# A change to a kernel

A Trainium2 kernel in raw Bass. Each change is traced through the code before it is run; then its result is given, and at the end why.

## The inputs

From the reference program:

~~~python
kernel_name = 'mk_perceiver_d1_seqx_r2_258c3a'
~~~

The reference program's inputs, by name, type and shape:

~~~text
x: float32 [16, 64, 512]
ctx_1024: float32 [16, 1601, 512]
mask_BxSxS2_ik1: int32 [16, 64, 1601]
L0_xattn_gamma: float32 [512]
L0_xattn_beta: float32 [512]
L0_attn_W_qkv: float32 [1536, 512]
L0_attn_W_out: float32 [512, 512]
L0_ffn_router_w: float32 [8, 512]
L0_ffn_expert_w1: float32 [8, 2048, 512]
L0_ffn_expert_w2: float32 [8, 512, 2048]
~~~

## The kernel

This version passes the check below. Parts that the changes do not touch are left out, as marked.

~~~python
from contextlib import ExitStack
import concourse.bass as bass
from concourse import mybir
ALU = mybir.AluOpType
ACT = mybir.ActivationFunctionType
AX = mybir.AxisListType
F32 = mybir.dt.float32
F32R = mybir.dt.float32r
I32 = mybir.dt.int32
P = 128
BATCH, SEQ, D = 16, 64, 512
T = 1601
TILES = BATCH * SEQ // P
KC = D // P
BLK = 512
CHUNKS = -(-T // P)
T_REST = T - (CHUNKS - 1) * P
NBLK = -(-T // BLK)
EXPERTS, FFN = 8, 2048
FB = FFN // BLK
FC = FFN // P
WB, WBLK = 2 * FB, KC * BLK
TOP_K = 2
TOKENS = TILES * P
SLOTS = (TOP_K * TOKENS + EXPERTS * (P - 1)) // P
ROOM = TOKENS // P + 1
PLACES = EXPERTS * ROOM
ROW = 16
WIDTHS = (288, 320, 288, 272, 256, 248, 240, 240)
MORE = 15
WIDEST = max(WIDTHS)
KINDS = WIDTHS + (P,)
LAG = 2
RING = 4
COUNT_AT = (5, 9, 13)
UP_BANKS = 3
TURN = 7
SCALE = float(D) ** -0.5
EPS = 1e-5
MASKED = -9000000000000000.0
LIMIT = 2.0 ** 53
HUGE = 3.0e38
GUESS = float(0x5F3759DF - 2 ** 31)
ROOT_SCALE = (1024.0 / 27.0) ** 2
C_ID, C_TRI, C_ONE, C_ME, C_SPARE, C_EXP = 0, P, 2 * P, 3 * P, 3 * P + 1, 3 * P + 2
C_ROOM = C_EXP + EXPERTS
C_SLOT = C_ROOM + EXPERTS
C_END = C_SLOT + SLOTS * EXPERTS
LOADED_TURNED = 3
PV_ORDER = [NBLK - 1] + list(range(NBLK - 1))
BANKS = 4
RESTS = 2
LAST = TILES - 1
def fill_order():
# ... lines 55 to 59 left out
    for n in range(KC):
        yield "wv", 0, n
    yield "qr", 0, 0
    for kind in ("xq", "rest0", "rest1"):
        yield kind, 1, 0
    for n in range(KC):
        yield "vo", 0, n
    for r in range(1, TILES):
        for n in range(NBLK):
            yield "p", r - 1, n
        for kind, t in (("logit", r - 3), ("xn", r - 2), ("qr", r), ("rank", r - 3), ("g", r - 2), ("s", r - 2),
                        ("u", r - 2), ("pt", r - 2), ("out", r - 2), ("xq", r + 1), ("rest0", r + 1),
                        ("rest1", r + 1), ("xr", r - 2)):
# ... lines 73 to 81 left out
FILLS = list(fill_order())
FILL = {key: i for i, key in enumerate(FILLS)}
def by_act(kind, t, n):
    if kind == "pt":
        return t == LAST - 1
    return n % 2 == 0 if kind in ("wq", "wk", "m") else kind not in ("vo", "out", "qr", "logit", "rank")
ACTS = [by_act(kind, t, n) for kind, t, n in FILLS]
def filled_at(kind, t, n=0):
    return FILL[kind, t, n] + 1
def copied_at(kind, t, n=0):
    i = FILL[kind, t, n]
    return ACTS[i], ACTS[:i + 1].count(ACTS[i])
def bank_at(kind, t, n=0):
    if kind == "wk":
        return n
    return NBLK + FILL[kind, t, n] % BANKS
def bank_before(kind, t, n=0):
    i = FILL[kind, t, n]
    return copied_at(*FILLS[i - BANKS]) if i >= BANKS else None
def scored_at(j, blk):
    return j * (NBLK - 1) + blk + 1
def summed_at(j, blk):
    return j * NBLK + PV_ORDER.index(blk) + 1
class Steps:
    def __init__(self, engine, semaphore):
        self.engine, self.semaphore, self.before, self.n = engine, semaphore, 0, 0
    def then_next(self, instruction):
        instruction.then_inc(self.semaphore, 1)
        self.n += 1
        self.engine.wait_ge(self.semaphore, self.before + self.n)
    def enter(self, turn, per_turn):
        self.start = self.before + self.n
        self.before, self.n, self.per_turn = turn * per_turn + self.start, 0, per_turn
    def leave(self, turns):
        assert self.n == self.per_turn, self.n
        self.before, self.n = self.start + turns * self.per_turn, 0
def tiles_in(width):
    return [(a, min(P, width - a)) for a in range(0, width, P)]
PER_CHUNK = [FC] * len(KINDS)
PER_BLOCK = [WB] * len(KINDS)
PER_WINDOW = [1] * len(KINDS)
PER_TILE = [len(tiles_in(width)) for width in KINDS]
PER_X = [KC] + PER_TILE[1:]
PER_THIRD = [[int(len(tiles_in(width)) > t) for width in KINDS] for t in range(3)]
PER_TURNED = [2 * int(width > 2 * P) for width in KINDS]
PER_TURNED_TILE = [len(tiles_in(width)) * int(width > 2 * P) for width in KINDS]
class Window:
    def __init__(self, kind, turn=None):
        self.kind, self.turn, self.width = kind, turn, KINDS[kind]
        self.tiles = tiles_in(self.width)
        self.turned = self.width > 2 * P
        self.par, self.ring = kind % 2, kind % 4
    def at(self, per_window, k=0):
        base = sum(per_window[:self.kind]) + k
        return base if self.turn is None else self.turn * per_window[self.kind] + base
STATIC = [Window(kind) for kind in range(EXPERTS)]
def block_due(w, c):
    if c % 2:
        return None
    if c < 8:
        return w, 4 + c // 2
    return (w + 1, c // 2 - 4) if w + 1 < EXPERTS else None
def yb_of(w, t):
    return (w.at(PER_TILE, t)) % 2 if w.turn is None else 0
def adds_before(w, half):
    if w.turn is None:
        return (w.at(PER_TILE) + 1 - half) // 2
    return STATIC_ADDS[half] + (w.turn if half == 0 else 0)
STATIC_ADDS = [(sum(PER_TILE[:EXPERTS]) + 1 - half) // 2 for half in range(2)]
def y_bank(w, t):
    return UP_BANKS + 2 * w.par + t
def y_free(w):
    same = [v for v in STATIC[:w.kind] if not v.turned and (w.turned or v.par == w.par)]
    return same[-1].at(PER_TILE, len(same[-1].tiles)) if same else 0
def build(nc, x, ctx_in, ctx_turned, mask, gamma, beta, w_qkv, w_out, w_router, w1, w2, consts, acc):
    tokens_x = nc.dram_tensor("tokens_x", (TOKENS + P, D), F32, kind="Internal").ap()
    slots_m = nc.dram_tensor("slots_m", (PLACES * P, ROW), F32, kind="Internal").ap()
    with ExitStack() as stack:
        def sb(name, shape, dt=F32):
            return stack.enter_context(nc.sbuf_tensor(name, shape, dt))
        def sem(name):
            return stack.enter_context(nc.semaphore(name))
# ... lines 164 to 170 left out
        with nc.sbuf_tensor("arena", [P, 45704], F32) as arena:
            pass
        with (nc.sbuf_tensor("before_raw", [P, 13312], F32), nc.sbuf_tensor("w_raw_a", [P, 6, WBLK], F32) as w_raw_a,
              nc.sbuf_tensor("w_raw_b", [P, 2, WBLK], F32) as w_raw_b):
            pass
        with (nc.sbuf_tensor("before_values", [P, 2048], F32), nc.sbuf_tensor("values_high", [P, KC, D], F32R) as values_high):
            pass
        with (nc.sbuf_tensor("before_low0", [P, 7680], F32), nc.sbuf_tensor("values_low0", [P, D], F32R) as values_low0):
            pass
        with (nc.sbuf_tensor("before_low1", [P, 40576], F32), nc.sbuf_tensor("values_low1", [P, D], F32R) as values_low1):
            pass
        with (nc.sbuf_tensor("before_low2", [P, 44680], F32), nc.sbuf_tensor("values_low2", [P, 2, D], F32R) as values_low2):
# ... lines 183 to 225 left out
        rw_sb = own_space[:, 2 * P:].rearrange("p (k e) -> p k e", k=KC)
        mask_sb = arena[:, 8192:8192 + T].bitcast(I32)
        bound = arena[:, 9793:9793 + T]
        prob = arena[:, 11394:11394 + T]
        prob_by_row = prob[:, 0:T - T_REST].rearrange("q (b p c) -> q b c p", p=P, c=BLK // P)
# ... lines 231 to 263 left out
        def rt(*dims):
            n = dims[0] * (dims[1] if len(dims) == 2 else 1)
            a = route[:, at[0]:at[0] + n]
            at[0] += n
            return a.rearrange("p (a b) -> p a b", a=dims[0]) if len(dims) == 2 else a
# ... lines 269 to 293 left out
        ps = stack.enter_context(nc.psum_tensor("ps", [P, 8 * BLK], F32))
        def bank(i, n=1):
            return ps[:, i * BLK:(i + n) * BLK]
        x_in, x1_in, x2_in = sem("x_in"), sem("x1_in"), sem("x2_in")
        x_later_in = [sem(f"x_later_in{i}") for i in range(2)]
        id_in, cst_in, gb_in = sem("id_in"), sem("cst_in"), sem("gb_in")
        wq_in, wk_in = [[sem(f"{name}_in{k}") for k in range(KC)] for name in ("wq", "wk")]
        vo_high, xn_high, xn_split = sem("vo_high"), sem("xn_high"), sem("xn_split")
        wv_in, wo_in, rw_in = sem("wv_in"), sem("wo_in"), sem("rw_in")
        ctx_here = [sem(f"ctx_here{b}") for b in range(NBLK - 1)]
        ctx_last_here = [sem(f"ctx_last_here{b}") for b in range(NBLK - 1)]
        ctxT_here = [sem(f"ctxT_here{b}") for b in range(NBLK - 1)]
        rest_here = [sem(f"rest_here{i}") for i in range(RESTS)]
        mask_in = sem("mask_in")
        v_own, p_own = sem("v_own"), sem("p_own")
        xq_ready = sem("xq_ready")
        filled = sem("filled")
        copied = {True: sem("copied_by_act"), False: sem("copied_by_dve")}
        scored = sem("scored")
        bound_ready = sem("bound_ready")
        masked = sem("masked")
        negtop_ready = sem("negtop_ready")
        exp_done = sem("exp_done")
        pv_block = sem("pv_block")
        att_read = sem("att_read")
        res1 = sem("res1")
        row_counted = sem("row_counted")
        table_set, zero_out, zeros_set, spare_out = sem("table_set"), sem("zero_out"), sem("zeros_set"), sem("spare_out")
        biased = sem("biased")
        pr_clear = sem("pr_clear")
        xn_ready = sem("xn_ready")
        top_ready = sem("top_ready")
        xn2_ready = sem("xn2_ready")
        picked, ratio_set, ratio_ready = sem("picked"), sem("ratio_set"), sem("ratio_ready")
        gates_ready = sem("gates_ready")
        pos_ready = sem("pos_ready")
        sent, acc_set = sem("sent"), sem("acc_set")
        count_done = sem("count_done")
        places_free = sem("places_free")
        x_out = [sem(f"x_out{i}") for i in range(2)]
        order_ready, more_ready = sem("order_ready"), sem("more_ready")
        row_steps = sem("row_steps")
        m_here = sem("m_here")
        places_listed, early_here, hot_ready = sem("places_listed"), sem("early_here"), sem("hot_ready")
        x_here = [sem(f"x_here{t}") for t in range(3)]
        raw_here = [sem(f"raw_here{j}") for j in range(WB)]
        w_high_ready, w_ready = sem("w_high_ready"), sem("w_ready")
        x_turned, x_high_ready, x_ready = sem("x_turned"), sem("x_high_ready"), sem("x_ready")
        up_done, gelu_done = sem("up_done"), sem("gelu_done")
        h_high_ready, h_ready = sem("h_high_ready"), sem("h_ready")
        down_done, first_tile_done = sem("down_done"), sem("first_tile_done")
        yT_by_act, yT_by_dve = sem("yT_by_act"), sem("yT_by_dve")
        y_turned, y_ready = sem("y_turned"), sem("y_ready")
        added = [sem(f"added{half}") for half in range(2)]
        block = stack.enter_context(nc.Block())
        def in_use(eng):
            return eng.value_load(used[0:1, :], min_val=0, max_val=MORE)
        def load_block(eng, e, j):
            w, n = (w2, j // 2) if j % 2 else (w1, j // 2)
            eng.dma_start(w_raw[j], w[bass.ds(e, 1), :, n * WBLK:(n + 1) * WBLK].rearrange("o p n -> p (o n)")
                          ).then_inc(raw_here[j], 16)
        def wait_past(eng, semaphore, value):
            if not isinstance(value, int) or value > 0:
                eng.wait_ge(semaphore, value)
        def tile_of(j):
            return res[:, j * D:(j + 1) * D]
        def runs(j):
            return 0 <= j < TILES
        def carry_waits(dve):
            dve.memset(small[:, 20:21], 0.0)
        def carry_pool_waits(pool, own, column=22):
            if not isinstance(own.before, int) or own.before + own.n >= 1:
                pool.wait_ge(own.semaphore, own.before + own.n)
            pool.tensor_tensor(small[:, column:column + 1], small[:, 21:22], small[:, 21:22], ALU.add
                               ).then_inc(own.semaphore, 1)
            own.n += 1
        def wait_copied(eng, kind, t, n=0):
            act, count = copied_at(kind, t, n)
            eng.wait_ge(copied[act], count)
        @block.sync
        def _(sp):
            def load_ctx(p, blk):
                if p == LAST:
                    sp.wait_ge(scored, scored_at(LAST, blk))
                elif p >= 1:
                    sp.wait_ge(pv_block, summed_at(p - 1, blk))
                for b in range(2):
                    sp.dma_start((ctxb_last if p == LAST else ctxb)[blk][:, b, :, :],
                                 ctx_in[2 * p + b, blk * BLK:(blk + 1) * BLK, :].rearrange("(p c) d -> p c d", p=P)
                                 ).then_inc((ctx_last_here if p == LAST else ctx_here)[blk], 16)
            def load_rest(p):
                for b in range(2):
                    sp.dma_start(rest[p % RESTS][0:T_REST, b, :], ctx_in[2 * p + b, (CHUNKS - 1) * P:T, :]
                                 ).then_inc(rest_here[p % RESTS], 16)
            def load_turned(p, blk):
                if p >= 1:
                    sp.wait_ge(scored, scored_at(p - 1, blk))
                for b in range(2):
                    sp.dma_start(ctxT[blk][:, b, :, :], ctx_turned[2 * p + b, :, LOADED_TURNED - 1 - blk, :, :]
                                 ).then_inc(ctxT_here[blk], 16)
            def load_mask(p):
                if p >= 1:
                    sp.wait_ge(bound_ready, p)
                sp.dma_start(mask_sb, mask[p * P:(p + 1) * P, :]).then_inc(mask_in, 16)
            def store_sum(t):
                act, count = copied_at("out", t)
                sp.wait_ge(copied[act], count)
                sp.dma_start(acc[t * P:(t + 1) * P, :], tile_of(t)).then_inc(acc_set, 16)
            def store_token(t):
                sp.wait_ge(xn2_ready, t + 1)
                sp.dma_start(tokens_x[t * P:(t + 1) * P, :], xr[t % 2]).then_inc(x_out[t % 2], 16)
# ... lines 405 to 427 left out
            for r in range(1, TILES):
                if runs(r + 1):
                    for blk in range(NBLK - 1):
                        load_turned(r + 1, blk)
                if runs(r + 2):
                    sp.dma_start(tile_of(r + 2), x[(r + 2) * P:(r + 3) * P, :]).then_inc(x_later_in[r % 2], 16)
                for blk in range(NBLK - 1):
                    load_ctx(r, blk)
                    if blk == 0 and runs(r + 2):
                        load_mask(r + 2)
                if r == LAST:
                    for blk in range(NBLK - 1):
                        sp.wait_ge(pv_block, summed_at(LAST - 1, blk))
                        load_block(sp, 0, 2 * blk)
                        load_block(sp, 0, 2 * blk + 1)
                if runs(r - 2):
                    store_token(r - 2)
            sp.wait_ge(pv_block, summed_at(LAST, 0))
            for j in range(6, WB):
                load_block(sp, 0, j)
            sp.wait_ge(zeros_set, 1)
            for t in range(LAST - 1, TILES + 1):
                sp.dma_start(tokens_x[t * P:(t + 1) * P, :], zeros).then_inc(spare_out, 16)
            sp.dma_start(acc[TOKENS:TOKENS + P, :], zeros).then_inc(spare_out, 16)
            for t in range(LAST - 1):
                store_sum(t)
            sp.wait_ge(spare_out, 4 * 16)
            for t in (LAST - 1, LAST):
                store_token(t)
                store_sum(t)
            sp.wait_ge(acc_set, 16 * TILES)
            for par in range(2):
                sp.wait_ge(x_out[par], 16 * (TILES // 2))
            sp.wait_ge(order_ready, 1)
            for w in STATIC[1:]:
                e = sp.value_load(order_i[0:1, w.kind:w.kind + 1], min_val=0, max_val=EXPERTS - 1)
                before = STATIC[w.kind - 1]
                for f in range(FB):
                    sp.wait_ge(up_done, before.at(PER_CHUNK, 4 * f + 4))
                    load_block(sp, e, 2 * f)
                    sp.wait_ge(down_done, before.at(PER_CHUNK, 4 * f + 4))
                    load_block(sp, e, 2 * f + 1)
            sp.wait_ge(more_ready, 1)
            more = in_use(sp)
            with sp.If(more > 0):
                with sp.Fori(0, MORE) as i:
                    with sp.If(more > i):
                        w = Window(EXPERTS, i)
                        e = sp.value_load(more_e[0:1, bass.ds(i, 1)], min_val=0, max_val=EXPERTS - 1)
                        sp.wait_ge(up_done, w.at(PER_CHUNK))
                        sp.wait_ge(down_done, w.at(PER_CHUNK))
                        for j in range(WB):
                            load_block(sp, e, j)
        @block.gpsimd
        def _(pool):
            own = Steps(pool, p_own)
            def bounds(p):
                pool.wait_ge(mask_in, p * 16 + 16)
                if p >= 1:
                    wait_copied(pool, "qr", p - 1)
                carry_pool_waits(pool, own)
                pool.tensor_scalar(bound, mask_sb, 0, MASKED - LIMIT, ALU.is_equal, ALU.mult).then_inc(bound_ready, 1)
            def add_bias(j):
                pool.wait_ge(xq_ready, j + 1)
                carry_pool_waits(pool, own)
                pool.tensor_tensor(tile_of(j), tile_of(j), bet, ALU.add).then_inc(biased, 1)
            def places_kept(t):
                pool.wait_ge(sent, t * (16 * TOP_K))
                if t < LAST:
                    pool.tensor_tensor(small[:, 40 + t:41 + t], small[:, 21:22], small[:, 21:22], ALU.add
                                       ).then_inc(places_free, 1)
            def send(t):
                par = t % 2
                if 1 <= t < LAST:
                    places_kept(t)
                pool.wait_ge(gates_ready, t + 1)
                pool.wait_ge(pos_ready, t + 1)
                carry_pool_waits(pool, own)
                for n in range(TOP_K):
                    where = bass.IndirectOffsetOnAxis(ap=pos[par][:, n:n + 1], axis=0)
                    pool.indirect_dma_start(out=slots_m, out_offset=where, in_=meta[par][:, n, :], in_offset=None
                                            ).then_inc(sent, 16)
            pool.iota(row_no, pattern=[[1, PLACES]], base=0, channel_multiplier=PLACES).then_inc(row_counted, 1)
            own.then_next(pool.memset(small[:, 21:22], 0.0))
            for n in range(2):
                pool.memset(small[:, 24 + n:25 + n], 0.0).then_inc(places_free, 1)
            bounds(0)
            pool.wait_ge(gb_in, 32)
            add_bias(0)
            bounds(1)
            pool.wait_ge(zero_out, 16)
            for r in range(1, TILES):
                add_bias(r)
                if runs(r + 1):
                    bounds(r + 1)
                if runs(r - 3):
                    send(r - 3)
            rows = Steps(pool, row_steps)
            def table(w, row, ring, here):
                n = len(w.tiles)
                pool.dma_start(ahead[ring][:, 0:n, :], slots_m[bass.ds(row, n * P), :].rearrange("(t p) d -> p t d", p=P)
                               ).then_inc(here, 16)
            def gather(w, ring):
                for t, (a, m) in enumerate(w.tiles):
                    carry_pool_waits(pool, rows, 27)
                    pool.indirect_dma_start(
                        out=xg[t][0:m, :], out_offset=None, in_=tokens_x,
                        in_offset=bass.IndirectOffsetOnAxis(ap=ahead[ring][:, t, :].bitcast(I32)[0:m, 1:2], axis=0)
                    ).then_inc(x_here[t], 16)
            def fetch(w, row):
                table(w, row, w.ring, m_here)
                pool.wait_ge(x_turned, w.at(PER_X))
                pool.wait_ge(m_here, w.at(PER_WINDOW, 1) * 16)
                gather(w, w.ring)
            pool.wait_ge(pv_block, summed_at(LAST, PV_ORDER[0]))
            pool.memset(zeros, 0.0).then_inc(zeros_set, 1)
            send(LAST - 2)
            pool.iota(place_no_i, pattern=[[1, WIDTHS[0]]], base=1, channel_multiplier=0).then_inc(places_listed, 1)
            pool.wait_ge(sent, (LAST - 1) * 16 * TOP_K)
            table(STATIC[0], 0, 3, early_here)
            pool.wait_ge(pv_block, NBLK * TILES)
            for par in range(2):
                pool.wait_ge(x_out[par], 16 * (TILES // 2 - 1))
            pool.wait_ge(spare_out, 4 * 16)
            pool.wait_ge(early_here, 16)
            gather(STATIC[0], 3)
            for t in range(LAST - 1, TILES):
                send(t)
            places_kept(TILES)
            def add(w):
                for half in range(2):
                    wait_past(pool, added[half], adds_before(w, half) * 16)
                for t, (a, m) in enumerate(w.tiles):
                    pool.wait_ge(y_ready, w.at(PER_TILE, t + 1))
                    carry_pool_waits(pool, own)
                    pool.indirect_dma_start(
                        out=acc, out_offset=bass.IndirectOffsetOnAxis(ap=ahead[w.ring][:, t, :].bitcast(I32)[0:m, 1:2],
                                                                      axis=0),
                        in_=yb[yb_of(w, t)][0:m, :], in_offset=None, compute_op=ALU.add).then_inc(added[yb_of(w, t)], 16)
            for par in range(2):
                pool.wait_ge(x_out[par], 16 * (TILES // 2))
            table(STATIC[0], 0, STATIC[0].ring, m_here)
# ... lines 570 to 591 left out
            for half in range(2):
                pool.wait_ge(added[half], STATIC_ADDS[half] * 16)
        @block.tensor
        def _(pe):
            att_ps = bank(NBLK - 1)
            def open_fill(kind, t, n=0):
                if (prev := bank_before(kind, t, n)) is not None:
                    act, count = prev
                    pe.wait_ge(copied[act], count)
                return bank(bank_at(kind, t, n))
            def turn_pieces(kind, raw, here):
                for k in range(KC):
                    pe.wait_ge(here[k], 16)
                    for hc in range(KC):
                        mm = pe.transpose(bank(bank_at(kind, 0, hc))[:, k * P:(k + 1) * P], raw[:, k, hc * P:(hc + 1) * P],
                                          ident)
                        if k == KC - 1:
                            mm.then_inc(filled, 1)
            def turn_weights(kind, raw, hc):
                o = open_fill(kind, 0, hc)
                for k in range(KC):
                    mm = pe.transpose(o[:, k * P:(k + 1) * P], raw[:, k, hc * P:(hc + 1) * P], ident)
                mm.then_inc(filled, 1)
# ... lines 615 to 623 left out
            def turn_rows(kind, t, rows):
                o = open_fill(kind, t)
                for k in range(KC):
                    mm = pe.transpose(o[:, k * P:(k + 1) * P], rows[:, k * P:(k + 1) * P], ident)
                mm.then_inc(filled, 1)
            def turn_query(p):
                pe.wait_ge(xq_ready, p + 1)
                turn_rows("xq", p, xq)
            def turn_rest(p):
                pe.wait_ge(rest_here[p % RESTS], p // RESTS * 32 + 32)
                for b in range(2):
                    o = open_fill(f"rest{b}", p)
                    for k in range(KC):
                        mm = pe.transpose(o[:, k * P:k * P + T_REST], rest[p % RESTS][0:T_REST, b, k * P:(k + 1) * P],
                                          ident[0:T_REST, 0:T_REST])
                    mm.then_inc(filled, 1)
# ... lines 640 to 650 left out
            def rest_scores(p):
                wait_copied(pe, "rest1", p)
                o = open_fill("qr", p)
                for k in range(KC):
                    for b in range(2):
                        mm = pe.matmul(o[64 * b:64 * b + 64, 0:T_REST], xqT[:, k, 64 * b:64 * b + 64],
                                       ctxT_rest[:, b, k, :], start=(k == 0), stop=(k == KC - 1))
                mm.then_inc(filled, 1)
# ... lines 659 to 688 left out
            def turn_first(t):
                pe.wait_ge(xn_ready, t + 1)
                turn_rows("xn", t, xn)
            def keys(t):
                wait_copied(pe, "xn", t)
                o = open_fill("g", t)
                for hc in range(KC):
                    for k in range(KC):
                        mm = pe.matmul(o[:, hc * P:(hc + 1) * P], scores_w[:, k, hc * P:(hc + 1) * P], xnT[:, k, :],
                                       start=(k == 0), stop=(k == KC - 1))
                mm.then_inc(filled, 1)
            def own_scores(t):
                wait_copied(pe, "g", t)
                o = open_fill("s", t)
                for k in range(KC):
                    for b in range(2):
                        q = slice(64 * b, 64 * b + 64)
                        mm = pe.matmul(o[q, q], gT[:, k, q], xnT[:, k, q], start=(k == 0), stop=(k == KC - 1))
                mm.then_inc(filled, 1)
# ... lines 708 to 717 left out
            def turn_own_probs(t):
                wait_copied(pe, "s", t)
                o = open_fill("pt", t)
                pe.transpose(o[:, 0:P], pr, ident).then_inc(filled, 1)
            def weigh(t):
                wait_copied(pe, "pt", t)
                wait_copied(pe, "u", t)
                o = open_fill("out", t)
                pe.matmul(o, prT, uu, start=True, stop=True).then_inc(filled, 1)
            def turn_second(t):
                pe.wait_ge(xn2_ready, t + 1)
                turn_rows("xr", t, xr[t % 2])
            def router(t):
                wait_copied(pe, "xr", t)
                if t == 0:
                    pe.wait_ge(rw_in, 16)
                o = open_fill("logit", t)
                for k in range(KC):
                    mm = pe.matmul(o[:, 0:EXPERTS], xrT[:, k, :], rw_sb[:, k, :], start=(k == 0), stop=(k == KC - 1))
                mm.then_inc(filled, 1)
            def ranks(t):
                par = t % 2
                pe.wait_ge(picked, t + 1)
                o = open_fill("rank", t)[:, 0:EXPERTS]
                pe.matmul(o, ones, cum[t], start=True, stop=False)
                pe.matmul(o, before_me, both[par], start=False, stop=True).then_inc(filled, 1)
            def first_rows():
                pe.wait_ge(masked, 2 * TILES)
# ... lines 746 to 752 left out
            def hot_rows(t):
                pe.wait_ge(hot_ready, t - LAST + 2)
                for k in range(KC):
                    mm = pe.matmul(bank(k)[:, 0:WIDTHS[0]], xr[t % 2][:, k * P:(k + 1) * P], hot[t % 2],
                                   start=False, stop=(t == LAST))
                    if t == LAST:
                        mm.then_inc(x_turned, 1)
            def keep_busy(n, o):
                for _ in range(n):
                    pe.transpose(o[:, 0:P], ident, ident)
# ... lines 763 to 782 left out
            for r in range(1, TILES):
                turn_prob(r - 1)
                if runs(r - 3):
                    router(r - 3)
                scores(r, 0)
                scores(r, 1)
                if runs(r - 2):
                    turn_first(r - 2)
                scores(r, 2)
                rest_scores(r)
                if runs(r - 3):
                    ranks(r - 3)
                if r == 2:
                    for n in range(KC - 2, KC):
                        wait_copied(pe, "m", 0, n)
                    wait_copied(pe, "vo", 0, KC - 1)
                if runs(r - 2):
                    keys(r - 2)
                sums(r - 1, PV_ORDER[0])
                if runs(r - 2):
                    own_scores(r - 2)
                    values(r - 2)
                sums(r - 1, PV_ORDER[1])
                if runs(r - 2):
                    turn_own_probs(r - 2)
                sums(r - 1, PV_ORDER[2])
                if runs(r - 2):
                    weigh(r - 2)
                sums(r - 1, PV_ORDER[3])
                if runs(r + 1):
                    turn_query(r + 1)
                    turn_rest(r + 1)
                if runs(r - 2):
                    turn_second(r - 2)
            turn_prob(LAST)
# ... lines 818 to 848 left out
            for kind, t, n in FILLS[-BANKS:]:
                wait_copied(pe, kind, t, n)
            pe.matmul(bank(6)[:, 0:EXPERTS], ones, cum[TILES], start=True, stop=True).then_inc(count_done, 1)
            keep_busy(6, bank(TURN))
            def turn_x(w, t):
                a, m = w.tiles[t]
                pe.wait_ge(x_here[t], w.at(PER_THIRD[t], 1) * 16)
                pe.wait_ge(x_ready, w.at(PER_X, t))
                o = bank(TURN)
                for k in range(KC):
                    mm = pe.transpose(o[:, k * P:k * P + m], xg[t][0:m, k * P:(k + 1) * P], ident[0:m, 0:m])
                mm.then_inc(x_turned, 1)
# ... lines 861 to 942 left out
            with pe.If(more > 0):
                with pe.Fori(0, MORE) as i:
                    with pe.If(more > i):
# ... lines 946 to 951 left out
                        for c in range(FC - LAG, FC):
                            down(w, c)
        @block.scalar
        def _(act):
            def copy_fill(kind, t, dst, n=0, shown=None):
                act.wait_ge(filled, filled_at(kind, t, n))
                o = bank(bank_at(kind, t, n))
                act.copy(dst, shown(o) if shown else o).then_inc(copied[True], 1)
            def by_chunk(o):
                return o.rearrange("p (k t) -> p k t", k=KC)
            def copy_query(p):
                act.wait_ge(filled, filled_at("xq", p))
                act.mul(xqT, by_chunk(bank(bank_at("xq", p))), SCALE).then_inc(copied[True], 1)
            def copy_rest(p):
                for b in range(2):
                    copy_fill(f"rest{b}", p, ctxT_rest[:, b, :, :], shown=lambda o: by_chunk(o)[:, :, 0:T_REST])
            def copy_probs(j):
                for n, blk in enumerate(PV_ORDER):
                    if blk < NBLK - 1:
                        copy_fill("p", j, probT[:, 4 * blk:4 * blk + 4, :], n, lambda o: o.rearrange("p (c q) -> p c q", c=4))
                    else:
                        copy_fill("p", j, probT[0:T_REST, CHUNKS - 1, :], n, lambda o: o[0:T_REST, 0:P])
            def load_rest(p):
                act.wait_ge(pv_block, summed_at(p - RESTS, NBLK - 1))
                for b in range(2):
                    act.dma_start(rest[p % RESTS][0:T_REST, b, :], ctx_in[2 * p + b, (CHUNKS - 1) * P:T, :]
                                  ).then_inc(rest_here[p % RESTS], 16)
            def exps(j):
                act.wait_ge(negtop_ready, j + 1)
                nc.scalar.activation(prob, prob, ACT.Exp, bias=negtop[:, j % 2:j % 2 + 1], scale=1.0,
                                     accum_out=rowsum[:, j % 2:j % 2 + 1]).then_inc(exp_done, 1)
            def own_exps(t):
# ... lines 984 to 989 left out
                for b in range(2):
                    q = slice(64 * b, 64 * b + 64)
                    e = nc.scalar.activation(pr[q, 64 * b:64 * b + 64], o[q, 64 * b:64 * b + 64], ACT.Exp,
                                             bias=own_negtop[q, :], scale=SCALE, accum_out=own_sum[q, :])
                e.then_inc(copied[True], 1)
            def high_xn(t):
                wait_copied(act, "xn", t)
                if t >= 1:
                    act.wait_ge(filled, filled_at("u", t - 1))
                act.copy(xn_parts[:, 0, :, :], xnT).then_inc(xn_high, 1)
            def gate_exp(t):
                act.wait_ge(ratio_set, t + 1)
                nc.scalar.activation(ratio[t % 2], ratio[t % 2], ACT.Exp).then_inc(ratio_ready, 1)
            def split_high(w, j):
                act.wait_ge(raw_here[j], w.at([1] * len(KINDS), 1) * 16)
                act.copy(w_high[j], w_raw[j]).then_inc(w_high_ready, 1)
# ... lines 1006 to 1012 left out
            act.dma_start(res[:, D:2 * D], x[P:2 * P, :]).then_inc(x1_in, 16)
            act.dma_start(gam, gamma.partition_broadcast(P)).then_inc(gb_in, 16)
            act.dma_start(bet, beta.partition_broadcast(P)).then_inc(gb_in, 16)
            act.dma_start(rw_sb, w_router.rearrange("p (k e) -> p k e", k=KC)).then_inc(rw_in, 16)
            for n in range(0, KC, 2):
# ... lines 1018 to 1029 left out
            for r in range(1, TILES):
                copy_probs(r - 1)
                if runs(r - 2):
                    copy_fill("xn", r - 2, xnT, shown=by_chunk)
                    high_xn(r - 2)
                if runs(r - 3):
                    gate_exp(r - 3)
                exps(r)
                if runs(r - 2):
                    copy_fill("g", r - 2, gT, shown=by_chunk)
                if runs(r - 2):
                    own_exps(r - 2)
                    copy_fill("u", r - 2, uu)
                if runs(r + 1):
                    load_rest(r + 1)
                if runs(r + 1):
                    copy_query(r + 1)
                    copy_rest(r + 1)
                if runs(r - 2):
                    copy_fill("xr", r - 2, xrT, shown=by_chunk)
            copy_probs(LAST)
# ... lines 1051 to 1072 left out
            def gelu(w, c):
                act.wait_ge(up_done, w.at(PER_CHUNK, c + 1))
                wait_past(act, h_ready, w.at(PER_CHUNK, c - 1))
                nc.scalar.activation(hid[:, c % 2, 0:w.width], bank(c % UP_BANKS)[:, 0:w.width], ACT.Gelu).then_inc(gelu_done, 1)
            def high_h(w, c):
                act.wait_ge(gelu_done, w.at(PER_CHUNK, c + 1))
                wait_past(act, down_done, w.at(PER_CHUNK, c - RING + 1))
                act.copy(h_ring[:, c % RING, 0, 0:w.width], hid[:, c % 2, 0:w.width]).then_inc(h_high_ready, 1)
            def high_x(w, t):
                a, m = w.tiles[t]
                act.wait_ge(x_turned, w.at(PER_X, t + 1))
                act.copy(xT_parts[w.par][0][:, :, a:a + m], bank(TURN).rearrange("p (k t) -> p k t", k=KC)[:, :, 0:m]
                         ).then_inc(x_high_ready, 1)
            def keep_y(w):
                act.wait_ge(down_done, w.at(PER_CHUNK, FC))
                wait_past(act, y_turned, w.at(PER_TURNED_TILE))
                for d in range(2):
                    act.copy(yT[:, d, 0:w.width], bank(UP_BANKS + d)[:, 0:w.width]).then_inc(yT_by_act, 1)
# ... lines 1091 to 1111 left out
                    more = in_use(act)
            with act.If(more > 0):
                with act.Fori(0, MORE) as i:
                    with act.If(more > i):
                        w = Window(EXPERTS, i)
                        for j in range(WB):
                            split_high(w, j)
                        high_x(w, 0)
                        for c in range(FC):
                            gelu(w, c)
                            high_h(w, c)
        @block.vector
        def _(dve):
            own = Steps(dve, v_own)
            def rsqrt(variance):
                own.then_next(dve.tensor_scalar(var, variance, EPS, ROOT_SCALE, ALU.add, ALU.mult))
                own.then_next(dve.tensor_scalar(rstd.bitcast(I32), var.bitcast(I32), -0.5, GUESS, ALU.mult, ALU.add))
                own.then_next(dve.scalar_tensor_tensor(out=half, in0=rstd, scalar=rstd, in1=var,
                                                       op0=ALU.mult, op1=ALU.mult))
                own.then_next(dve.scalar_tensor_tensor(out=half, in0=half, scalar=-10.0 / 3.0, in1=half,
                                                       op0=ALU.add, op1=ALU.mult))
                own.then_next(dve.scalar_tensor_tensor(out=rstd, in0=half, scalar=5.0, in1=rstd,
                                                       op0=ALU.add, op1=ALU.mult))
                own.then_next(dve.scalar_tensor_tensor(out=half, in0=rstd, scalar=rstd, in1=var,
                                                       op0=ALU.mult, op1=ALU.mult))
                own.then_next(dve.scalar_tensor_tensor(out=rstd, in0=half, scalar=-64.0 / 3.0, in1=rstd,
                                                       op0=ALU.add, op1=ALU.mult))
            def moments(src):
                carry_waits(dve)
                own.then_next(dve.bn_stats(stats, src))
                carry_waits(dve)
                own.then_next(dve.bn_aggr(mv, stats))
            def normalize(dst, src):
                moments(src)
                rsqrt(mv[:, 1:2])
                return dve.tensor_scalar(dst, src, mv[:, 0:1], rstd, ALU.subtract, ALU.mult)
            def copy_fill(kind, n, dst):
                dve.wait_ge(filled, filled_at(kind, 0, n))
                dve.tensor_copy(dst, bank(bank_at(kind, 0, n))).then_inc(copied[False], 1)
            def queries(p):
                if p < 3:
                    dve.wait_ge((x_in, x1_in, x2_in)[p], 16)
                else:
                    dve.wait_ge(x_later_in[p % 2], (p - 1) // 2 * 16)
                if p >= 1:
                    dve.wait_ge(filled, filled_at("xq", p - 1))
                normalize(xq, tile_of(p)).then_inc(xq_ready, 1)
            def softmax(j):
                dve.wait_ge(bound_ready, j + 1)
                if j >= 1:
                    dve.wait_ge(filled, filled_at("p", j - 1, NBLK - 1))
                for a, b, blk in ((0, 2 * BLK, 1), (2 * BLK, 3 * BLK, 2)):
                    dve.wait_ge(scored, scored_at(j, blk))
                    dve.scalar_tensor_tensor(out=prob[:, a:b], in0=bound[:, a:b], scalar=LIMIT, in1=ps[:, a:b],
                                             op0=ALU.add, op1=ALU.min).then_inc(masked, 1)
                dve.wait_ge(filled, filled_at("qr", j))
                dve.scalar_tensor_tensor(out=prob[:, 3 * BLK:T], in0=bound[:, 3 * BLK:T], scalar=LIMIT,
                                         in1=bank(bank_at("qr", j))[:, 0:T_REST], op0=ALU.add, op1=ALU.min
                                         ).then_inc(copied[False], 1)
                dve.wait_ge(masked, j * 2 + 2)
                wait_copied(dve, "qr", j)
                own.then_next(dve.tensor_reduce(top, prob, AX.X, ALU.max))
                dve.tensor_scalar(negtop[:, j % 2:j % 2 + 1], top, -1.0, None, ALU.mult).then_inc(negtop_ready, 1)
            def attended(j):
                dve.wait_ge(exp_done, j + 1)
                own.then_next(dve.reciprocal(inv, rowsum[:, j % 2:j % 2 + 1]))
                dve.wait_ge(pv_block, j * NBLK + NBLK)
                moments(bank(NBLK - 1))
                own.then_next(dve.tensor_scalar(var, mv[:, 1:2], inv, inv, ALU.mult, ALU.mult))
                rsqrt(var)
                own.then_next(dve.tensor_tensor(rstd, rstd, inv, ALU.mult))
                if j == 0:
                    dve.wait_ge(filled, filled_at("vo", 0, KC - 1))
                else:
                    dve.wait_ge(filled, filled_at("xn", j - 1))
                dve.scalar_tensor_tensor(out=att, in0=bank(NBLK - 1), scalar=mv[:, 0:1], in1=gam,
                                         op0=ALU.subtract, op1=ALU.mult).then_inc(att_read, 1)
                dve.wait_ge(att_read, j + 1)
                dve.wait_ge(biased, j + 1)
                dve.scalar_tensor_tensor(out=tile_of(j), in0=att, scalar=rstd, in1=tile_of(j),
                                         op0=ALU.mult, op1=ALU.add).then_inc(res1, 1)
            def first_norm(t):
                dve.wait_ge(res1, t + 1)
                if t == 0:
                    dve.wait_ge(filled, filled_at("vo", 0, KC - 1))
                if t >= 1:
                    dve.wait_ge(filled, filled_at("xn", t - 1))
                normalize(xn, tile_of(t)).then_inc(xn_ready, 1)
            def tops(t):
                dve.wait_ge(filled, filled_at("s", t))
                o = bank(bank_at("s", t))
                for b in range(2):
                    q = slice(64 * b, 64 * b + 64)
                    own.then_next(dve.tensor_reduce(own_top[q, :], o[q, 64 * b:64 * b + 64], AX.X, ALU.max))
                dve.tensor_scalar(own_negtop, own_top, -SCALE, None, ALU.mult).then_inc(top_ready, 1)
            def own_sums(t):
                wait_copied(dve, "s", t)
                own.then_next(dve.reciprocal(own_inv, own_sum))
            def copy_pt(t):
                own_sums(t)
                dve.wait_ge(filled, filled_at("pt", t))
                dve.tensor_copy(prT, bank(bank_at("pt", t))[:, 0:P]).then_inc(copied[False], 1)
            def low_xn(t):
                dve.wait_ge(xn_high, t + 1)
                dve.tensor_tensor(xn_parts[:, 1, :, :], xnT, xn_parts[:, 0, :, :].bitcast(F32), ALU.subtract
                                  ).then_inc(xn_split, 1)
            def second_norm(t):
                dve.wait_ge(filled, filled_at("out", t))
                dve.scalar_tensor_tensor(out=tile_of(t), in0=bank(bank_at("out", t)), scalar=own_inv,
                                         in1=tile_of(t), op0=ALU.mult, op1=ALU.add).then_inc(copied[False], 1)
                wait_copied(dve, "out", t)
                if t >= 2:
                    dve.wait_ge(filled, filled_at("xr", t - 2))
                    dve.wait_ge(x_out[t % 2], t // 2 * 16)
                normalize(xr[t % 2], tile_of(t)).then_inc(xn2_ready, 1)
            def route_first(t):
                par = t % 2
                dve.wait_ge(filled, filled_at("logit", t))
                dve.tensor_copy(logit, bank(bank_at("logit", t))[:, 0:EXPERTS]).then_inc(copied[False], 1)
                wait_copied(dve, "logit", t)
                src = logit
                for n in range(TOP_K):
# ... lines 1234 to 1236 left out
                    own.then_next(dve.scalar_tensor_tensor(out=tmp, in0=src, scalar=best[:, n:n + 1], in1=expert_key,
                                                           op0=ALU.is_equal, op1=ALU.mult))
                    own.then_next(dve.tensor_reduce(low, tmp, AX.X, ALU.min))
                    own.then_next(dve.tensor_scalar(pick[par][n], tmp, low, None, ALU.is_equal))
                    if n == 0:
                        own.then_next(dve.scalar_tensor_tensor(out=logit2, in0=pick[par][0], scalar=-HUGE, in1=logit,
# ... lines 1243 to 1247 left out
                par = t % 2
                dve.wait_ge(places_free, t + 1)
                own.then_next(dve.tensor_copy(meta_i[par][:, :, 1], token.to_broadcast([P, TOP_K])))
                own.then_next(dve.tensor_scalar(token, token, float(P), None, ALU.add))
                dve.wait_ge(ratio_ready, t + 1)
                own.then_next(dve.tensor_scalar(low, ratio[par], 1.0, None, ALU.add))
                own.then_next(dve.reciprocal(meta[par][:, 0, 0:1], low))
                dve.tensor_tensor(meta[par][:, 1, 0:1], ratio[par], meta[par][:, 0, 0:1], ALU.mult).then_inc(gates_ready, 1)
            def route_second(t):
                par = t % 2
                dve.wait_ge(filled, filled_at("rank", t))
                dve.tensor_tensor(rank, bank(bank_at("rank", t))[:, 0:EXPERTS], room_row, ALU.add).then_inc(copied[False], 1)
                wait_copied(dve, "rank", t)
                own.then_next(dve.tensor_tensor(ranked, picks[par],
                                                rank.unsqueeze(1).to_broadcast([P, TOP_K, EXPERTS]), ALU.mult))
                own.then_next(dve.tensor_reduce(posf, ranked, AX.X, ALU.add))
                dve.tensor_copy(pos[par], posf).then_inc(pos_ready, 1)
            def hot_places(t):
                par = t % 2
                dve.wait_ge(filled, filled_at("rank", t))
                own.then_next(dve.scalar_tensor_tensor(out=hot_place[par], in0=bank(bank_at("rank", t))[:, 0:1], scalar=1.0,
                                                       in1=both[par][:, 0:1], op0=ALU.add, op1=ALU.mult))
                dve.tensor_scalar(hot[par], place_no, hot_place[par], None, ALU.is_equal).then_inc(hot_ready, 1)
            def split_low(w, j):
                dve.wait_ge(w_high_ready, w.at(PER_BLOCK, j + 1))
                dve.tensor_tensor(w_low[j], w_raw[j], w_high[j].bitcast(F32), ALU.subtract).then_inc(w_ready, 1)
            own.then_next(dve.memset(nobody, 0.0))
            for meta_row in meta:
                dve.memset(meta_row, 0.0)
            dve.wait_ge(row_counted, 1)
            own.then_next(dve.tensor_scalar(row_no, row_no, P - 1, None, ALU.bitwise_and))
            dve.tensor_scalar(nobody[:, :, 1].bitcast(I32), row_no, float(TOKENS), None, ALU.add
                              ).then_inc(table_set, 1)
            dve.memset(pr, 0.0).then_inc(pr_clear, 1)
            own.then_next(dve.memset(cum[0], 0.0))
            for kind, dst in (("wq", turned_q), ("wk", turned_k)):
                for n in range(1, KC, 2):
                    copy_fill(kind, n, dst[:, n, :])
            queries(0)
            for n in range(1, KC, 2):
                copy_fill("m", n, scores_w[:, n, :])
            dve.wait_ge(cst_in, 16)
            own.then_next(dve.tensor_copy(token, me))
            own.then_next(dve.tensor_scalar(room_row, room_at, float(ROOM * P) / TOKENS, None, ALU.mult))
            for p in range(EXPERTS):
                own.then_next(dve.memset(capacity[:, p:p + 1], float(WIDTHS[p])))
            queries(1)
            softmax(0)
            for n in range(KC):
                dve.wait_ge(vo_high, n + 1)
                dve.tensor_tensor(values_low[n], bank(bank_at("vo", 0, n)), values_high[:, n, :].bitcast(F32), ALU.subtract
                                  ).then_inc(copied[False], 1)
            for r in range(1, TILES):
                if runs(r - 3):
                    route_first(r - 3)
                softmax(r)
                if runs(r - 2):
                    low_xn(r - 2)
                if runs(r - 3):
                    gates(r - 3)
                    route_second(r - 3)
                if runs(r - 2):
                    tops(r - 2)
                if runs(r + 1):
                    queries(r + 1)
                if runs(r - 2):
                    copy_pt(r - 2)
                    second_norm(r - 2)
                attended(r - 1)
                first_norm(r - 1)
            route_first(LAST - 2)
            split_low(STATIC[0], 0)
            low_xn(LAST - 1)
            gates(LAST - 2)
            route_second(LAST - 2)
            attended(LAST)
            tops(LAST - 1)
            first_norm(LAST)
            own_sums(LAST - 1)
            low_xn(LAST)
            second_norm(LAST - 1)
            tops(LAST)
            dve.wait_ge(places_listed, 1)
            own.then_next(dve.tensor_copy(place_no, place_no_i))
            copy_pt(LAST)
            second_norm(LAST)
            route_first(LAST - 1)
            route_first(LAST)
            hot_places(LAST - 1)
            hot_places(LAST)
            route_second(LAST - 1)
            route_second(LAST)
            gates(LAST - 1)
            for k in range(KC):
                dve.wait_ge(x_high_ready, k + 1)
                dve.tensor_tensor(xT_parts[0][1][:, k, 0:WIDTHS[0]], bank(k)[:, 0:WIDTHS[0]],
                                  xT_parts[0][0][:, k, 0:WIDTHS[0]].bitcast(F32), ALU.subtract).then_inc(x_ready, 1)
            dve.wait_ge(count_done, 1)
            own.then_next(dve.tensor_copy(count, bank(6)[:, 0:EXPERTS]))
            gates(LAST)
            split_low(STATIC[0], 1)
            by_pair, wide = [P, EXPERTS, EXPERTS], [P, MORE, EXPERTS]
            def count_order():
                own.then_next(dve.scalar_tensor_tensor(out=key, in0=count, scalar=float(EXPERTS), in1=expert_key,
                                                       op0=ALU.mult, op1=ALU.subtract))
                own.then_next(dve.memset(key[:, 0:1], HUGE))
                own.then_next(dve.tensor_tensor(pairs, key.unsqueeze(1).to_broadcast(by_pair),
                                                key.unsqueeze(2).to_broadcast(by_pair), ALU.is_gt))
                own.then_next(dve.tensor_reduce(place, pairs, AX.X, ALU.add))
                own.then_next(dve.tensor_tensor(pairs, place.unsqueeze(1).to_broadcast(by_pair),
                                                slot_no[:, 0:EXPERTS, :], ALU.is_equal))
                own.then_next(dve.tensor_tensor(pairs2, pairs, expert_key.unsqueeze(1).to_broadcast(by_pair), ALU.mult))
                own.then_next(dve.tensor_reduce(order_f, pairs2, AX.X, ALU.add))
# ... lines 1361 to 1395 left out
            def low_h(w, c):
                dve.wait_ge(h_high_ready, w.at(PER_CHUNK, c + 1))
                dve.tensor_tensor(h_ring[:, c % RING, 1, 0:w.width], hid[:, c % 2, 0:w.width],
                                  h_ring[:, c % RING, 0, 0:w.width].bitcast(F32), ALU.subtract).then_inc(h_ready, 1)
            def low_x(w, t):
                a, m = w.tiles[t]
                dve.wait_ge(x_high_ready, w.at(PER_X, t + 1))
                dve.tensor_tensor(xT_parts[w.par][1][:, :, a:a + m], bank(TURN).rearrange("p (k t) -> p k t", k=KC)[:, :, 0:m],
                                  xT_parts[w.par][0][:, :, a:a + m].bitcast(F32), ALU.subtract).then_inc(x_ready, 1)
            def keep_y(w):
                dve.wait_ge(down_done, w.at(PER_CHUNK, FC))
                wait_past(dve, y_turned, w.at(PER_TURNED_TILE))
                for d in range(2, KC):
                    dve.tensor_copy(yT[:, d, 0:w.width], bank(UP_BANKS + d)[:, 0:w.width]).then_inc(yT_by_dve, 1)
# ... lines 1410 to 1467 left out
def kernel(x, ctx_1024, mask_BxSxS2_ik1, L0_xattn_gamma, L0_xattn_beta, L0_attn_W_qkv, L0_attn_W_out,
# ... lines 1469 to 1499 left out
    args = [nc.dram_tensor(k, v.shape, mybir.dt.from_np(v.dtype), kind="ExternalInput").ap() for k, v in a.items()]
    out = nc.dram_tensor("out_0", (TOKENS + P, D), F32, kind="ExternalOutput").ap()
# ... lines 1502 to 1505 left out
~~~

## The check

Each version is built for the chip and then run in the instruction-level simulator with its race detector on. The run must end, and the outputs must be finite and agree with the reference within bounds. A version can fail by a data race, a semaphore race, a deadlock, NaN or inf, wrong values, a read of memory that it has not written, or a refusal by the build. The simulator fills memory that was never written with NaN and refuses most reads of bytes that still belong to an earlier tile.

## Change 1, to the kernel above

~~~diff
--- before.py
+++ after.py
@@ -345,7 +345,7 @@
         yT_by_act, yT_by_dve = sem("yT_by_act"), sem("yT_by_dve")
         y_turned, y_ready = sem("y_turned"), sem("y_ready")
         added = [sem(f"added{half}") for half in range(2)]
-        block = stack.enter_context(nc.Block())
+        block = stack.enter_context(nc.Block(no_gpsimd_drain=True))
         def in_use(eng):
             return eng.value_load(used[0:1, :], min_val=0, max_val=MORE)
         def load_block(eng, e, j):
@@ -481,12 +481,6 @@
         @block.gpsimd
         def _(pool):
             own = Steps(pool, p_own)
-            def bounds(p):
-                pool.wait_ge(mask_in, p * 16 + 16)
-                if p >= 1:
-                    wait_copied(pool, "qr", p - 1)
-                carry_pool_waits(pool, own)
-                pool.tensor_scalar(bound, mask_sb, 0, MASKED - LIMIT, ALU.is_equal, ALU.mult).then_inc(bound_ready, 1)
             def add_bias(j):
                 pool.wait_ge(xq_ready, j + 1)
                 carry_pool_waits(pool, own)
@@ -511,15 +505,11 @@
             own.then_next(pool.memset(small[:, 21:22], 0.0))
             for n in range(2):
                 pool.memset(small[:, 24 + n:25 + n], 0.0).then_inc(places_free, 1)
-            bounds(0)
             pool.wait_ge(gb_in, 32)
             add_bias(0)
-            bounds(1)
             pool.wait_ge(zero_out, 16)
             for r in range(1, TILES):
                 add_bias(r)
-                if runs(r + 1):
-                    bounds(r + 1)
                 if runs(r - 3):
                     send(r - 3)
             rows = Steps(pool, row_steps)
@@ -1156,6 +1146,9 @@
                 if p >= 1:
                     dve.wait_ge(filled, filled_at("xq", p - 1))
                 normalize(xq, tile_of(p)).then_inc(xq_ready, 1)
+            def bounds(j):
+                dve.wait_ge(mask_in, j * 16 + 16)
+                dve.tensor_scalar(bound, mask_sb, 0, MASKED - LIMIT, ALU.is_equal, ALU.mult).then_inc(bound_ready, 1)
             def softmax(j):
                 dve.wait_ge(bound_ready, j + 1)
                 if j >= 1:
@@ -1292,7 +1285,9 @@
             for p in range(EXPERTS):
                 own.then_next(dve.memset(capacity[:, p:p + 1], float(WIDTHS[p])))
             queries(1)
+            bounds(0)
             softmax(0)
+            bounds(1)
             for n in range(KC):
                 dve.wait_ge(vo_high, n + 1)
                 dve.tensor_tensor(values_low[n], bank(bank_at("vo", 0, n)), values_high[:, n, :].bitcast(F32), ALU.subtract
@@ -1309,6 +1304,7 @@
                 if runs(r - 2):
                     tops(r - 2)
                 if runs(r + 1):
+                    bounds(r + 1)
                     queries(r + 1)
                 if runs(r - 2):
                     copy_pt(r - 2)
~~~

### Trace

1. The diff, hunk by hunk.
- Hunk 1 passes `no_gpsimd_drain=True` to `nc.Block`; it touches the end of the GpSimd stream.
- Hunks 2 and 3 remove `bounds(p)` and its calls from GpSimd; they touch `bound`, `mask_sb`, `mask_in`, `bound_ready`, `copied[False]`, `p_own`.
- Hunk 4 adds `bounds(j)` on VectorE: a wait on `mask_in`, a write of `bound`, an increment of `bound_ready`.
- Hunks 5 and 6 call `bounds(0)` before `softmax(0)`, `bounds(1)` after it, and `bounds(r + 1)` after `tops(r - 2)`.

2. Waits removed with the GpSimd block. These are `mask_in >= p*16+16`, `wait_copied(pool, "qr", p - 1)` and the `carry_pool_waits` step. The new version keeps only the first. `p_own` is counted through `own.n`, so its targets drop along with the eight removed increments.

3. Is `bound` overwritten while `softmax` still reads it? The readers are three `scalar_tensor_tensor` instructions: two increment `masked` (columns 0:1024, 1024:1536) and one increments `copied[False]` (1536:1601). `softmax(j)` then runs `dve.wait_ge(masked, j * 2 + 2)` and `wait_copied(dve, "qr", j)`.
- j = 0: `masked >= 2` and the "qr" copy are both passed before `bounds(1)`.
- r = 3: `masked >= 8` precedes `bounds(4)`.
- r = 6: `masked >= 14` precedes `bounds(7)`, the last call.
The removed "qr" wait is therefore already made by VectorE inside `softmax`.

4. Read after write on VectorE. The Trainium skill, "VectorE: DVE Perf Modes", warns that a same-engine read after a write needs a semaphore. `softmax(j)` opens with `dve.wait_ge(bound_ready, j + 1)`. `bounds(0)` gives 1, `bounds(1)` gives 2 for `softmax(1)`, and r = 6 gives 8 for `softmax(7)`. One engine increments, and each increment precedes its wait in program order.

5. `mask_sb` and `mask_in`. `load_mask(p)` waits `bound_ready >= p`, so mask p is loaded only after `bounds(p - 1)` has read mask p−1. Only one load is in flight, and targets 16, 32, …, 128 are each met by one DMA.

6. Can VectorE now stall on `mask_in` in a cycle? `load_mask(r + 2)` is issued in SP iteration r after three things:
- `load_turned(r + 1, blk)`, which needs `scored_at(r, blk)`.
- `load_ctx(r, 0)`, which needs `pv_block >= summed_at(r - 1, 0)`. With `PV_ORDER = [3, 0, 1, 2]` that is `sums(r - 1, PV_ORDER[1])` in PE iteration r.
- `bound_ready >= r + 2`, given by `bounds(r + 1)` in VectorE iteration r.
That `sums` follows `own_scores` and `values`, whose waits need VectorE work of iteration r up to `low_xn`, and none from r+1. The consumer `bounds(r + 2)` sits in iteration r+1. For r = 1, mask 3 needs `bounds(2)` and is consumed at r = 2. For r = 5, mask 7 is consumed at r = 6. No cycle arises here.

7. Masks 0 to 2 come from the SP prologue. Lines 405 to 427, `scores`, `sums` and `values` are left out. `load_mask(1)` needs `bounds(0)`, which now follows `queries(1)`; `load_mask(2)` needs `bounds(1)`, which now follows `softmax(0)`. GpSimd's `bounds(1)` already waited for the "qr" 0 copy in `softmax(0)`, so mask 2 hardly moves. `bounds(0)` comes later than before: loads queued behind `load_mask(1)` are held until `queries(1)` ends. That call needs `x1_in`, issued by ScalarE, and the "xq" 0 fill. The constants behind `cst_in` are also needed first; their load is not printed.

8. Did GpSimd lose ordering it drew from the removed waits?
- `add_bias(j)` waits `xq_ready >= j + 1`, after `normalize` has read `tile_of(j)`.
- `bet` is covered by `gb_in >= 32`.
- `send(t)` waits `sent`, `gates_ready`, `pos_ready`, and `zero_out` earlier.
- `carry_pool_waits` still waits on `p_own` before each write of `small[:, 22:23]`.
- The memset of `zeros` follows `pv_block >= summed_at(7, 3) = 29`, which lies downstream of `softmax(7)` and so of `bounds(7)`.
Each access has its own line.

9. Operand legality. The input is int32 SBUF, 128 × 1601, and the output is fp32; VectorE converts integer operands to fp32, and a comparison with 0 is exact. `arena` ranges 8192:9793 and 9793:11394 are disjoint. There is one SBUF input and the scalars are immediates, so values match the GpSimd form. The neighbours `tops` and `queries` touch neither range.

10. Hunk 1. The Trainium skill does not say what this argument does. The printed GpSimd stream ends with `pool.wait_ge(added[half], STATIC_ADDS[half] * 16)`, so the static accumulating DMAs into `acc` complete first. Lines 570 to 591, with the extra windows, are left out.

11. Weighing. No fault follows from the printed lines. The riskiest new access is the write of `bound` by `bounds(r + 1)` over data that `softmax(r)` reads, closed by `wait_copied(dve, "qr", j)` with the `masked` wait. Open risks are the prologue order of step 7 and the `Block` argument. The forecast is a pass.

Verdict before the run: it passes the check (chance of passing: 82 in 100).

### Result

The version failed with a data race.

~~~text
RaceCondition: Single-core race (core 0)
READ(arena) without proper synchronization with prior op WRITE(arena) that updates gb_in to 16, but this READ only waited on gb_in >= 0. The prior op is SDMA packets on HWDGE queue of Activation (qActDynamicHW) engines 0,1,2,3,4,5,6,7,8,9,10,11,12,13,14,15 (#3 on engine 0).
Prior Instruction I-6450 : ACT DMACopy out=[dt.float32@arena_set+41088:[[45704, 128], [1, 512]]] in=[dt.float32@in_gamma_set:[[0, 128], [1, 512]]] queue=qActDynamicHW mode=Copy oob_is_err=True cce_op=AluOpType.bypass single_packet=False ant_dge_precooked=True  update:S[gb_in]+=16
Current Instruction I-8078 : DVE TensorScalarPtr wait:S[filled]>=27 out=[dt.float32@arena_set+4096:[[45704, 128], [1, 512]]] in=[dt.float32@ps_set+1536:[[4096, 128], [1, 512]], dt.float32@small_set+6:[[64, 128], [1, 1]], dt.float32@arena_set+41088:[[45704, 128], [1, 512]]] op0=AluOpType.subtract reverse0=False op1=AluOpType.mult reverse1=False apply_transpose=False is_tensor_scalar_addr=False is_scalar_tensor_tensor=True is_tensor_tensor_scan=False negate_second_output=False  update:S[att_read]++1
~~~

## Trying a fix

The message says the VectorE read of `gam` (columns 41088:41600) that updates `att_read` has no order after ScalarE's `gamma` DMA, which adds 16 to `gb_in`. It is the first `scalar_tensor_tensor` of `attended(0)`; its `wait_ge(biased, j + 1)` comes only later. Before the change GpSimd ran `wait_ge(gb_in, 32)`, `add_bias(0)`, `bounds(1)`, and `softmax(1)` waited for `bound_ready >= 2` ahead of `attended(0)`. Moving `bounds(1)` to VectorE makes `bound_ready` a signal of VectorE itself and cuts that chain. VectorE needs its own wait, for 32, since two DMAs share `gb_in`. The `j == 0` branch just before the read serves every later `attended`. No other printed read of `gam` exists, and `bet` is read behind GpSimd's own wait.

~~~diff
--- before.py
+++ after.py
@@ -1175,4 +1175,5 @@
                 own.then_next(dve.tensor_tensor(rstd, rstd, inv, ALU.mult))
                 if j == 0:
+                    dve.wait_ge(gb_in, 32)
                     dve.wait_ge(filled, filled_at("vo", 0, KC - 1))
                 else:
~~~

Both DMAs behind `gb_in` are issued in ScalarE's prologue, so 32 arrives without help from `attended(0)`, and no count changes. The remaining risk is a second lost chain: GpSimd's `zero_out` wait used to precede `bounds(2)` and therefore `softmax(2)`. If the left-out layout reuses the bytes of `nobody`, a race may show there. The left-out prologue and the `Block` argument are lesser risks, so a pass is likely but not certain. Chance of passing: 77 in 100.

The patched version passed the check.

The pass confirms that VectorE's own `wait_ge(gb_in, 32)` closes the race; the patched version was not run on a chip. The patch cures the fault and keeps `bounds` on VectorE. The forecast's risk over `nobody` guessed at the left-out layout and did not show. "the first `scalar_tensor_tensor` of `attended(0)`" is false: `rsqrt(var)` issues five before it. No run tested `no_gpsimd_drain=True` alone.

## Why change 1 failed

The rule comes from the Trainium skill, "DMA: Bandwidth & Descriptors": only the full completion count says that the data has landed, and with two DMAs on one semaphore a count of 16 can be a mix of both. Before the change, GpSimd's wait for 32 reached VectorE through `bound_ready`. By that rule a chip is exposed too: nothing orders the load before the read, though the load is issued early (not run on a chip).

The trace in hindsight. Step 2's list of removed waits is true, but it looked only inside `bounds`: `pool.wait_ge(gb_in, 32)` stays on GpSimd, yet it stood before the call `bounds(1)`, and its link to VectorE was lost. Step 8 asked only "Did GpSimd lose ordering it drew from the removed waits?" and wrote there "`bet` is covered by `gb_in >= 32`". It never asked who reads `gam`, the other tensor counted on `gb_in`. Step 4 noted "One engine increments" and took it as safe, without asking what the cross-engine wait had carried before.

The printed code showed it: `gb_in` is waited on only in the GpSimd block, `attended` reads `in1=gam`, and its `biased` wait comes after that instruction. Left-out lines could still have held another chain; the message's `gb_in >= 0` shows that none reached this read. The counts in steps 2, 3 and 8 recount correctly (eight removed increments, `masked` 2, 8, 14, `pv_block` 29). Step 11's "No fault follows from the printed lines" is false.

To carry over. When the producer of a semaphore moves to another engine, the one that waits on it included, list every wait the old engine had passed before each increment, including waits outside the moved function. Check that each later access of the consumer that relied on one of those waits is still ordered, by a wait of its own or through another signal.
